# A change to a kernel

A Trainium2 kernel in raw Bass. Each change is traced through the code before it is run; then its result is given, and at the end why.

## The inputs

The reference program's inputs, by name, type and shape:

~~~text
x: float32 [128, 64, 128]
adj: float32 [64, 64]
L0_gnn_w1_loop: float32 [128, 128]
L0_gnn_w1_neigh: float32 [128, 128]
L0_gnn_b1: float32 [128]
L0_gnn_w2_loop: float32 [128, 128]
L0_gnn_w2_neigh: float32 [128, 128]
L0_gnn_b2: float32 [128]
L0_ffn_gate_w: float32 [128, 8]
L0_ffn_gate_b: float32 [8]
L0_ffn_W1: float32 [8, 128, 256]
L0_ffn_b1: float32 [8, 256]
L0_ffn_W2: float32 [8, 256, 128]
L0_ffn_b2: float32 [8, 128]
L1_gnn_W1: float32 [128, 128]
L1_gnn_b1: float32 [128]
L1_gnn_W2: float32 [128, 128]
L1_gnn_b2: float32 [128]
L1_ffn_Wr: float32 [128, 8]
L1_ffn_br: float32 [8]
L1_ffn_W1: float32 [8, 128, 256]
L1_ffn_b1: float32 [8, 256]
L1_ffn_W2: float32 [8, 256, 128]
L1_ffn_b2: float32 [8, 128]
L1_ffn_gamma: float32 [128]
L1_ffn_beta: float32 [128]
~~~

## The kernel

This version passes the check below. Parts that the changes do not touch are left out, as marked.

~~~python
from contextlib import ExitStack
import numpy as np
import concourse.bass as bass
from concourse import mybir
F32 = mybir.dt.float32
BF16 = mybir.dt.bfloat16
ALU = mybir.AluOpType
ACT = mybir.ActivationFunctionType
ET = mybir.EngineType
AX_X = mybir.AxisListType.X
P = 128
GRAPHS, NODES, D = 128, 64, 128
TOKENS = GRAPHS * NODES
BLOCKS = 4
TILE = BLOCKS * P
TILES = TOKENS // TILE
PAIRS = TILES // 2
EXPERTS, HIDDEN = 8, 256
CHUNKS = HIDDEN // P
LN_EPS = 1e-5
CAPACITY = float(-(-TOKENS * 5 // 4 // EXPERTS))
GRAPHS_PER_TILE = TILE // NODES
STEPS = NODES
STEPS_PER_PAIR = STEPS // PAIRS
SECTIONS = 16
ROUNDS = 6
SPAN_LO, SPAN = -0.01, 2.04
TINY_B2 = 1e-36
BIG = 1e18
DEFLATION = 8 * 2.0 ** -24
GROUP = 4
GROUPS = 2 * GRAPHS // GROUP + EXPERTS
RING = 4
AHEAD = 2
SLOTS = GROUPS * GROUP
GCOLS = GROUP * NODES
assert GROUPS % RING == 0 and GRAPHS // GROUP <= GROUPS
CONSTS = {}
# ... lines 39 to 46 left out
KEPT = CONSTS["spread"][0]
N_CONSTS = _at
# ... lines 49 to 51 left out
    def put(name, value):
        a, b = CONSTS[name]
        t[:, a:b] = np.asarray(value, np.float32).reshape(P, b - a)
# ... lines 55 to 79 left out
ORDER_A = [(n, int(i)) for n, i in (item.split(":") for item in """
# ... lines 81 to 88 left out
FRONT = ("stat1", "aggr1", "std1", "inv1", "apply1")
ROUTE = ("rA", "exp", "rB", "gT", "cg")
def walk_a(engine, item, begin=lambda where, it: None):
    def body(it, front, route, first):
        for name, i in ORDER_A:
            if name in FRONT:
                if front:
                    item(name, i, it + 1, False)
            elif name in ROUTE:
                if route:
                    item(name, i, it - 1, False)
            else:
                item(name, i, it, first)
    begin("before", 0)
    for name, i in ORDER_A:
        if name in FRONT:
            item(name, i, 0, True)
    begin("first", 0)
    body(0, True, False, True)
    with engine.Fori(1, PAIRS - 1) as it:
        begin("loop", it)
        body(it, True, True, False)
    begin("last", 0)
    body(PAIRS - 1, False, True, False)
    begin("after", 0)
    for name, i in ORDER_A:
        if name in ROUTE:
            item(name, i, PAIRS - 1, False)
UNITS = [(u, e) for u in (0, 1) for e in range(EXPERTS)]
ROWS_PER_UNIT = NODES // len(UNITS)
def build(nc, x, adj, a0, b0, a1, b1, consts, out):
    ctx = ExitStack()
    with ctx:
        def sb(name, shape, dt=F32):
            return ctx.enter_context(nc.sbuf_tensor(name, shape, dt))
        def sem(name):
            return ctx.enter_context(nc.semaphore(name))
        X = sb("X", [P, TOKENS // P, D])
        XT = sb("XT", [P, TOKENS + GCOLS])
        total_T = sb("total_T", [P, TOKENS + GCOLS])
        gates3 = total_T[0:96, 0:TOKENS // 2].bitcast(BF16)
        W0a, W0b_ = (total_T[:, a:a + EXPERTS * HIDDEN] for a in (TOKENS // 2, TOKENS // 2 + EXPERTS * HIDDEN))
        W0a = W0a.rearrange("p (e f) -> p e f", f=HIDDEN)
        W0b = W0b_.rearrange("p (c e d) -> p c e d", c=CHUNKS, d=D)
        W1 = sb("W1", [P, EXPERTS, 2 * HIDDEN])
        ring = sb("ring", [P, RING, 2 * HIDDEN])
        gw = sb("gw", [P, 6, P])
        b0a = sb("b0a", [P, CHUNKS, EXPERTS])
        b1a = sb("b1a", [P, CHUNKS, EXPERTS])
        b0b = sb("b0b", [96, 3, D], BF16)
# ... lines 139 to 142 left out
        wide = sb("wide", [P, 3 * D + 2 * EXPERTS])
        C = sb("C", [P, KEPT])
        spread = sb("spread", [P, EXPERTS, P], BF16)
        work = [sb(f"work{i}", [P, TILE]) for i in range(12)]
# ... lines 147 to 151 left out
        A, AH_Q = red[:, 0, :], red[:, 1:3, :]
        H = sb("H", [P, P])
# ... lines 154 to 162 left out
        lo = sb("lo", [P, 4])
# ... lines 164 to 176 left out
        split = sb("split", [P, 2 * BLOCKS, 96], BF16)
        V = sb("V", [P, 14, NODES])
        vs = sb("vs", [P, 32])
        means = sb("means", [P, GRAPHS])
        rd = sb("rd", [P, 20, EXPERTS])
        wT = sb("wT", [EXPERTS, GRAPHS])
        sel = sb("sel", [P, 3, EXPERTS])
        by_rank = sb("by_rank", [P, 2, 2])
        in_slot = sb("in_slot", [P, 2, SLOTS])
        slot_gate = sb("slot_gate", [P, SLOTS])
        slot_graph = sb("slot_graph", [1, SLOTS], mybir.dt.int32)
        group_expert = sb("group_expert", [1, GROUPS + AHEAD], mybir.dt.int32)
        mvE = sb("mvE", [P, 2, 2, BLOCKS, 2])
        sdE = sb("sdE", [P, 2, 2, BLOCKS])
        invE = sb("invE", [P, 2, 2, 2, BLOCKS])
        bank = [ctx.enter_context(nc.psum_tensor(f"bank{i}", [P, TILE], F32)) for i in range(8)]
        def const(name):
            a, b = CONSTS[name]
            return C[:, a:b]
# ... lines 196 to 198 left out
        od = out.rearrange("(k g) n d -> (g n) k d", g=P // NODES)
        s = {n: sem(n) for n in (
            "loaded", "x_in", "cleared", "adj_in", "spread_in",
            "prep_pe", "prep_act", "prep_dve", "dve0", "dve1", "dve2", "dve3", "dveA_before", "dveA_first", "dveA_loop", "dveA_last", "dveA_after", "dveB", "dveC", "dveE_first", "dveE_loop", "dveE_last", "phase", "var", "r_exp", "x3",
            "stat1", "aggr1", "std1", "inv1", "apply1", "T1", "G1", "cT1", "cG1", "M1", "relu1", "B1",
            "ctok", "G2", "cG2", "M2", "relu2", "B2", "x1a", "x1b", "stat2", "aggr2", "std2", "inv2",
            "apply2", "T2", "cT2", "logit", "rA", "exp", "rB", "gT", "cg", "h1", "sq", "h2", "fold",
            "fcopy", "turn", "kept_T", "weights", "lo_in", "lo_set",
            "up", "wide_ps", "act", "scaled", "down", "y_sb", "y_ps", "x2", "lo_ps",
            "bias", "started", "x_group", "w_group", "up1", "act1", "scaled1", "down1", "added", "beta1",
            "e_in", "e_T", "e_stat", "e_std", "e_inv", "e_norm", "e_done", "stored0", "stored1",
            "v_pe", "v_dve", "v_act",
# ... lines 211 to 214 left out
        def numbers(engine, table, at, count, largest):
            return nc.values_load_multi_w_load_instructions(
                table[0:1, bass.ds(at, count)], engines=(engine,), min_val=0, max_val=largest,
                skip_runtime_bounds_check_because="the table is clamped to this range")[1]
        def group_x(i):
            return work[8 + i // 2][:, (i % 2) * GCOLS:(i % 2 + 1) * GCOLS]
        def halves(tile):
            return tile[:, 0:GCOLS], tile[:, GCOLS:2 * GCOLS]
        def tile3(ap):
            return ap.rearrange("p (k d) -> p k d", d=D)
        LOADS = 21
        @block.sync
        def _(sp):
            L = s["loaded"]
# ... lines 229 to 250 left out
            for g in range(3):
                sp.dma_start(b0raw[32 * g:32 * g + EXPERTS, 0, :], b0["b2"]).then_inc(L, 16)
            sp.dma_start(b1b[:], b1["b2"]).then_inc(L, 16)
            sp.dma_start(flag[:].rearrange("p k i -> p (k i)"),
                         consts[:, KEPT:N_CONSTS]).then_inc(s["spread_in"], 16)
# ... lines 256 to 262 left out
            for half in (0, 1):
                sp.wait_ge(s[f"stored{half}"], 16 * TILES // 2)
        @block.gpsimd
        def _(pool):
# ... lines 267 to 272 left out
            nc.gpsimd.memset(total_T[:, TOKENS:TOKENS + GCOLS], 0.0)
            nc.gpsimd.memset(b0raw[:], 0.0)
            nc.gpsimd.memset(split[:], 0.0).then_inc(s["cleared"], 1)
            for wa, wb, ba, src in ((W0a, W0b, b0a, b0),
                                    (W1[:, :, 0:HIDDEN], W1[:, :, HIDDEN:2 * HIDDEN]
                                     .rearrange("p e (c d) -> p c e d", d=D), b1a, b1)):
                pool.dma_start(wa, src["W1"].rearrange("e d f -> d e f")).then_inc(s["weights"], 16)
                for c in range(CHUNKS):
                    pool.dma_start(wb[:, c], src["W2"][:, c * P:(c + 1) * P, :].rearrange("e p d -> p e d")) \
                        .then_inc(s["weights"], 16)
                    with nc.allow_non_contiguous_dma("a bias by hidden feature"):
                        pool.dma_start(ba[:, c], src["b1"][:, c * P:(c + 1) * P].rearrange("e p -> p e")) \
                            .then_inc(s["weights"], 16)
            with pool.Fori(0, PAIRS) as it:
                for u in (0, 1):
                    pool.wait_ge(s["cT2"], 2 * it + u + 1)
                    nc.gpsimd.tensor_copy(XT[:, bass.ds((2 * it + u) * TILE, TILE)], work[2 + u][:]) \
                        .then_inc(s["kept_T"], 1)
            pool.wait_ge(s["phase"], 3 * 5)
            beta = wide[:, 2 * D:3 * D]
            with pool.Fori(0, TILES) as t:
                for k in range(BLOCKS):
# ... lines 295 to 297 left out
                last.then_inc(s["beta1"], 1)
            pool.wait_ge(s["phase"], 3 * 6)
            def gather(it):
                for i in range(RING):
                    n = it * RING + i
                    graphs = numbers(ET.Pool, slot_graph, n * GROUP, GROUP, GRAPHS + GROUP - 1)
                    if type(n) is not int:
                        pool.wait_ge(s["up1"], n - RING + 1)
                    for g, graph in enumerate(graphs):
                        last = nc.gpsimd.tensor_copy(group_x(i)[:, g * NODES:(g + 1) * NODES],
                                                     XT[:, bass.ds(graph * NODES, NODES)])
                    last.then_inc(s["x_group"], 1)
# ... lines 310 to 312 left out
        T, G, HB = bank[0:2], bank[2:4], bank[4:6]
        M, E = bank[6], bank[7]
        def end_phase(eng, n):
            eng.drain().then_inc(s["phase"], 1)
            eng.wait_ge(s["phase"], 3 * n)
        @block.tensor
        def _(pe):
            def mm(o, l, r, start=True, stop=True):
                return nc.tensor.matmul(o, l, r, start=start, stop=stop)
            def transposes(dst, src):
                for k in range(BLOCKS):
                    last = nc.tensor.transpose(dst[:, k * P:(k + 1) * P], src[:, k * P:(k + 1) * P], ident)
                return last
            pe.wait_ge(s["loaded"], 16 * LOADS)
            pe.wait_ge(s["adj_in"], 32)
            nc.tensor.transpose(T[0][:, 0:P], adjB[:], ident).then_inc(s["prep_pe"], 1)
# ... lines 329 to 334 left out
            def item(name, i, p, first):
# ... lines 336 to 377 left out
                elif name == "gT":
                    pe.wait_ge(s["rB"], p + 1)
                    if type(p) is int:
                        pe.wait_ge(s["relu2"], 2 * PAIRS)
                    else:
                        pe.wait_ge(s["relu2"], 2 * p + 4)
# ... lines 384 to 391 left out
                elif name == "turn":
                    pe.wait_ge(s["fcopy"], step + 1)
                    mm(E[:, 0:NODES], H[:, 0:1].broadcast_to([P, P]), red[:, 1, :])
                    mm(E[:, 2 * NODES:4 * NODES], H[:], AH_Q).then_inc(s["turn"], 1)
            walk_a(pe, item)
            end_phase(pe, 2)
            def experts(it, Wa, Wb, bias, q, multisect):
                n0 = it * len(UNITS)
                if multisect:
                    pe.wait_ge(s["lo_set"], it + 1)
                    pe.wait_ge(s[q["x2"]], 2 * it + 1)
                    mm(bank[5][:, 0:1], const("twice"), lo[:, 0:1]).then_inc(s["lo_ps"], 1)
                def down(k):
                    u, e = UNITS[k]
                    pe.wait_ge(s[q["scaled"]], n0 + k + 1)
                    for c in range(CHUNKS):
                        last = mm(bank[6 + u][:], Wb[:, c, e, :], work[4 + 2 * (k % 2) + c][:],
                                  start=False, stop=(e == EXPERTS - 1 and c == CHUNKS - 1))
                    if e == EXPERTS - 1:
                        last.then_inc(s[q["down"]], 1)
                def turn(u):
                    pe.wait_ge(s[q["y_sb"]], 2 * it + u + 1)
                    if multisect:
                        pe.wait_ge(s["lo_in"], it + 1)
                    pe.wait_ge(s[q["x2"]], 2 * it + u + 1)
                    transposes(bank[5], work[8 + u]).then_inc(s[q["y_ps"]], 1)
                for k, (u, e) in enumerate(UNITS):
                    if k >= 2:
                        pe.wait_ge(s[q["act"]], n0 + k - 1)
                    cols = bass.ds((2 * it + u) * TILE, TILE)
                    for c in range(CHUNKS):
                        last = mm(bank[2 * (k % 2) + c][:], Wa[:, e, c * P:(c + 1) * P], XT[:, cols])
                    last.then_inc(s[q["up"]], 1)
                    if e == 0:
                        bias(it, u)
                    if k > 0:
                        down(k - 1)
                    if q["wide"]:
                        mm(bank[4][:], spread[0:96, e, :], gates3[:, cols]).then_inc(s["wide_ps"], 1)
                    if k == EXPERTS + 2:
                        turn(0)
                down(len(UNITS) - 1)
                turn(1)
            QB = dict(up="up", act="act", scaled="scaled", down="down", y_sb="y_sb", y_ps="y_ps", x2="x2",
                      wide=True)
            QD = dict(up="up1", act="act1", scaled="scaled1", down="down1", y_sb="y_sb1", y_ps="y_ps1",
                      x2="x3", wide=False)
            def token_bias(it, u):
                for i in range(3):
                    mm(bank[6 + u][:], b0b[:, i, :], gates3[:, bass.ds((2 * it + u) * TILE, TILE)],
                       start=(i == 0), stop=False)
            pe.wait_ge(s["kept_T"], TILES)
            pe.wait_ge(s["weights"], 16 * 2 * (1 + 2 * CHUNKS))
            with pe.Fori(0, ROUNDS + 1) as it:
                experts(it, W0a, W0b, token_bias, QB, True)
            experts(ROUNDS + 1, W0a, W0b, token_bias, QB, False)
            end_phase(pe, 3)
            N = NODES
            q = s["v_pe"]
            def after(n):
                pe.wait_ge(s["v_dve"], n)
            after(1)
            mm(bank[0][:, 0:2 * N], const("upper_half"), V[:, 0:2, :]).then_inc(q, 1)
            mm(bank[1][:, 0:1], ident[:, N - 1:N].broadcast_to([P, P]), probe[:, SECTIONS // 2:SECTIONS // 2 + 1]) \
                .then_inc(q, 1)
# ... lines 457 to 470 left out
            after(9)
            mm(bank[1][:, 0:P], const("twice")[0:N, :], V[0:N, 9:11, :]).then_inc(q, 1)
            after(10)
            nc.tensor.transpose(bank[2][:, 0:P], adjB[:], ident).then_inc(q, 1)
# ... lines 475 to 524 left out
            def up(n, i):
                pe.wait_ge(s["x_group"], n + 1)
                pe.wait_ge(s["w_group"], n + 1)
                if type(n) is not int or n >= 2:
                    pe.wait_ge(s["act1"], n - 1)
                for c in range(CHUNKS):
                    last = mm(halves(bank[i % 2])[c], ring[:, i, c * P:(c + 1) * P], group_x(i))
                last.then_inc(s["up1"], 1)
            def down(n, i):
                pe.wait_ge(s["scaled1"], n + 1)
                if type(n) is not int or n >= 2:
                    pe.wait_ge(s["added"], n - 1)
                for c in range(CHUNKS):
                    last = mm(bank[2 + i % 2][:, 0:GCOLS], ring[:, i, HIDDEN + c * P:HIDDEN + (c + 1) * P],
                              halves(work[2 + i % 2])[c], start=(c == 0), stop=(c == CHUNKS - 1))
                last.then_inc(s["down1"], 1)
            def groups(it, first):
                for i in range(RING):
                    n = it * RING + i
                    up(n, i)
                    if i or not first:
                        down(n - 1, (i - 1) % RING)
# ... lines 547 to 551 left out
            def rows(it, first):
                for half in (0, 1):
                    for u in (0, 1):
                        t = 4 * it + 2 * half + u
                        if not first:
                            pe.wait_ge(s["e_norm"], 2 * it + half - 1)
                        pe.wait_ge(s["e_in"], t + 1)
                        transposes(bank[4 + 2 * half + u], work[8 + 2 * half + u]).then_inc(s["e_T"], 1)
# ... lines 560 to 563 left out
        def _(act):
            def copy(o, i):
                return nc.scalar.activation(o, i, ACT.Copy)
# ... lines 567 to 572 left out
            def item(name, i, p, first):
# ... lines 574 to 611 left out
                elif name == "cT2":
                    act.wait_ge(s["T2"], n)
                    copy(work[2 + i][:], T[i][:]).then_inc(s["cT2"], 1)
                elif name == "exp":
                    act.wait_ge(s["rA"], p + 1)
# ... lines 617 to 626 left out
                elif name == "fcopy":
                    act.wait_ge(s["fold"], step + 1)
                    copy(red[:, 1, :], E[:, NODES:2 * NODES]).then_inc(s["fcopy"], 1)
            walk_a(act, item)
            end_phase(act, 2)
            def experts(it, ba, q):
                n0 = it * len(UNITS)
                for k, (u, e) in enumerate(UNITS):
                    act.wait_ge(s[q["up"]], n0 + k + 1)
                    if k >= 2:
                        act.wait_ge(s[q["scaled"]], n0 + k - 1)
                    for c in range(CHUNKS):
                        last = nc.scalar.activation(work[2 * (k % 2) + c][:], bank[2 * (k % 2) + c][:],
                                                    ACT.Gelu, bias=ba[:, c, e:e + 1])
                    last.then_inc(s[q["act"]], 1)
                    if q["wide"] and k == EXPERTS:
                        leave(it, 0, q)
                if q["wide"]:
                    leave(it, 1, q)
            def leave(it, u, q):
                act.wait_ge(s[q["down"]], 2 * it + u + 1)
                copy(work[8 + u][:], bank[6 + u][:]).then_inc(s[q["y_sb"]], 1)
            QB = dict(up="up", act="act", scaled="scaled", down="down", y_sb="y_sb", wide=True)
            QD = dict(up="up1", act="act1", scaled="scaled1", down="down1", y_sb="y_sb1", wide=False)
            with act.Fori(0, PAIRS) as it:
                experts(it, b0a, QB)
            end_phase(act, 3)
            act.wait_ge(s["v_dve"], SQRT_AT)
            nc.scalar.activation(vs[0:NODES, 1:2], vs[0:NODES, 0:1], ACT.Sqrt).then_inc(s["v_act"], 1)
            end_phase(act, 4)
            with act.Fori(0, PAIRS) as it:
                for what in ("agg", "hid", "xT"):
                    for u in (0, 1):
                        n = 2 * it + u + 1
                        if what == "agg":
# ... lines 662 to 664 left out
                            act.wait_ge(s["c_agg"], n)
                            copy(work[4 + u][:], G[u][:]).then_inc(s["c_aggsb"], 1)
                        elif what == "hid":
                            act.wait_ge(s["c_h"], n)
                            nc.scalar.activation(work[6 + u][:], HB[u][:], ACT.Relu, bias=gb[:, 2:3]) \
                                .then_inc(s["c_hT"], 1)
                        else:
# ... lines 672 to 674 left out
                            act.wait_ge(s["c_xT"], n)
                            copy(XT[:, bass.ds((2 * it + u) * TILE, TILE)], HB[u][:]).then_inc(s["c_xTsb"], 1)
            end_phase(act, 5)
            for k, (o, i) in enumerate(((2, 1), (6, 5), (11, 10))):
                act.wait_ge(s["r_exp"], k + 1)
                nc.scalar.activation(rd[:, o, :], rd[:, i, :], ACT.Exp).then_inc(s["r_act"], 1)
            end_phase(act, 6)
            def weights(expert, i):
                copy(ring[:, i, :].unsqueeze(1), W1[:, bass.ds(expert, 1), :]).then_inc(s["w_group"], 1)
            def groups(it, first):
                for i in range(RING):
                    n = it * RING + i
                    now, _, ahead = numbers(ET.Activation, group_expert, n, AHEAD + 1, EXPERTS - 1)
                    act.wait_ge(s["up1"], n + 1)
                    if not first or n >= 2:
                        act.wait_ge(s["scaled1"], n - 1)
                    for c in range(CHUNKS):
                        last = nc.scalar.activation(halves(work[i % 2])[c], halves(bank[i % 2])[c], ACT.Gelu,
                                                    bias=b1a[:, c, bass.ds(now, 1)])
                    last.then_inc(s["act1"], 1)
                    if not first or n >= RING - AHEAD:
                        act.wait_ge(s["down1"], n + AHEAD - RING + 1)
                    weights(ahead, (i + AHEAD) % RING)
            for i, e in enumerate(numbers(ET.Activation, group_expert, 0, AHEAD, EXPERTS - 1)):
                weights(e, i)
            groups(0, True)
            with act.Fori(1, GROUPS // RING) as it:
                groups(it, False)
            end_phase(act, 7)
            def fixed_place(h, half):
                for u in (0, 1):
                    copy(work[8 + 2 * half + u][:], total_T[:, bass.ds((2 * h + u) * TILE, TILE)]) \
                        .then_inc(s["e_in"], 1)
            def norms(it, first, last_pass):
                for half in (0, 1):
                    h = 2 * it + half
# ... lines 711 to 731 left out
        def _(dve):
            V_ = nc.vector
            class Link:
                def __init__(self, name, it=0, per=0):
                    self.sem, self.base, self.per, self.n = s[name], it * per, per, 0
                def __call__(self, ins):
                    self.n += 1
                    ins.then_inc(self.sem, 1)
                    dve.wait_ge(self.sem, self.base + self.n)
                def done(self):
                    assert not self.per or self.n == self.per, self.n
            def part(link, at=15):
                V_.tensor_copy(hold[:, at:at + 1], const("eps"))
            def norm_stats(link, src, ready, n):
                part(link)
                for k in range(BLOCKS):
                    last = V_.bn_stats(st[:, k, :], src[:, k, :])
                link(last)
                part(link)
                for k in range(BLOCKS):
                    last = V_.bn_aggr(mv[:, k, :], st[:, k, :])
                link(last)
                V_.tensor_copy(r1[:, 2, 0:1], mv[:, 0, 0:1]).then_inc(s[ready], 1)
            def norm_apply(link, dst, src, std, n):
                dve.wait_ge(s[std], n)
                link(V_.reciprocal(sd[:, 1, :], sd[:, 0, :]))
                for k in range(BLOCKS):
                    last = V_.tensor_scalar(dst[:, k, :], src[:, k, :], mv[:, k, 0:1], sd[:, 1, k:k + 1],
                                            ALU.subtract, ALU.mult)
                return last
# ... lines 762 to 781 left out
            V_.tensor_scalar(sd[:, 1, 0:1], vs[:, 3:4], 1e-30, None, ALU.max).then_inc(s["prep_dve"], 1)
# ... lines 783 to 787 left out
            V_.tensor_scalar(work[0][:, 0:P], ident, vs[:, 5:6], None, ALU.mult).then_inc(s["prep_dve"], 1)
# ... lines 789 to 796 left out
            V_.tensor_copy(red[:, 2, :], ident[:, 0:NODES]).then_inc(s["prep_dve"], 1)
            end_phase(dve, 1)
            gate_b = wide[:, 3 * D:3 * D + EXPERTS]
            PB = 2 * BLOCKS
            def by_block(ap):
                return ap.rearrange("p (k e) -> p k e", e=EXPERTS)
            def over_experts(ap):
                return ap.unsqueeze(2).broadcast_to([P, PB, EXPERTS])
# ... lines 805 to 812 left out
            def take_turned():
                return V_.tensor_copy(red[:, 0:3:2, :], E[:, 2 * NODES:4 * NODES]
                                      .rearrange("p (a n) -> p a n", n=NODES))
            def item(name, i, p, first, link):
# ... lines 817 to 850 left out
                elif name == "rA":
                    dve.wait_ge(s["logit"], 2 * p + 2)
                    L = rt[:, 0, :]
# ... lines 854 to 918 left out
            def begin(where, it):
                if where == "loop":
                    links_a["now"] = Link("dveA_loop", it - 1, LINKS_A)
                else:
                    links_a["now"] = Link("dveA_" + where)
            walk_a(dve, lambda name, i, p, first: item(name, i, p, first, links_a["now"]), begin)
            N = NODES
# ... lines 926 to 936 left out
            V_.tensor_copy(dcat[N:P, :], diag[N:P, N - 1::-1]).then_inc(s["x2"], 1)
            end_phase(dve, 2)
            def round_begin(link, it):
                dve.wait_ge(s["lo_ps"], it + 1)
                V_.tensor_copy(lo[:, 0:1], bank[5][:, 0:1]).then_inc(s["lo_in"], 1)
                dve.wait_ge(s["lo_in"], it + 1)
                link(V_.tensor_scalar(probe[:], const("iota"), C[:, bass.ds(CONSTS["widths"][0] + it, 1)],
                                      lo[:, 0:1], ALU.mult, ALU.add))
                link(V_.tensor_tensor(piv[:], probe[:].unsqueeze(1).broadcast_to([P, N, SECTIONS]),
                                      dcat[:].unsqueeze(2).broadcast_to([P, N, SECTIONS]), ALU.subtract))
            def sturm_rows(link, k):
                for i in range(k * ROWS_PER_UNIT, (k + 1) * ROWS_PER_UNIT):
                    if i:
                        link(V_.scalar_tensor_tensor(piv[:, i, :], rec[:, i - 1, :], b2n[:, i - 1:i],
                                                     piv[:, i, :], ALU.mult, ALU.add))
                    link(V_.reciprocal(rec[:, i, :], piv[:, i, :]))
            def round_end(link, it):
                link(V_.tensor_scalar(flag[:], piv[:].rearrange("p i k -> p k i"), 0.0, None, ALU.is_gt))
                link(V_.reduce_sum(cnt[:, 0, :], flag[:], AX_X))
                link(V_.tensor_scalar(cnt[:, 1, :], cnt[:, 0, :], const("which"), 0.0, ALU.is_le, ALU.add,
                                      accum_out=lo[:, 1:2]))
                link(V_.tensor_scalar(lo[:, 2:3], lo[:, 1:2], -1.0, None, ALU.add))
                V_.scalar_tensor_tensor(lo[:, 0:1], lo[:, 2:3], C[:, bass.ds(CONSTS["widths"][0] + it, 1)],
                                        lo[:, 0:1], ALU.mult, ALU.add).then_inc(s["lo_set"], 1)
            def add_tile(it, u):
                xs = X[:, bass.ds((2 * it + u) * BLOCKS, BLOCKS), :]
                dve.wait_ge(s["y_ps"], 2 * it + u + 1)
                V_.tensor_tensor(xs, tile3(bank[5][:]), xs, ALU.add).then_inc(s["x2"], 1)
            def first_experts(it, link, multisect):
                n0 = it * len(UNITS)
                if multisect:
                    round_begin(link, it)
                for k, (u, e) in enumerate(UNITS):
                    dve.wait_ge(s["wide_ps"], n0 + k + 1)
                    dve.wait_ge(s["act"], n0 + k + 1)
                    for c in range(CHUNKS):
                        last = V_.tensor_tensor(work[4 + 2 * (k % 2) + c][:], work[2 * (k % 2) + c][:],
                                                bank[4][:], ALU.mult)
                    last.then_inc(s["scaled"], 1)
                    if multisect:
                        sturm_rows(link, k)
                    if k == EXPERTS + 2:
                        add_tile(it, 0)
                add_tile(it, 1)
                if multisect:
                    round_end(link, it)
            with dve.Fori(0, ROUNDS + 1) as it:
                link = Link("dveB", it, LINKS_B)
                first_experts(it, link, True)
                link.done()
            first_experts(ROUNDS + 1, None, False)
            end_phase(dve, 3)
            link = Link("dve2")
            mid = SECTIONS // 2
            def give(ins):
                ins.then_inc(s["v_dve"], 1)
# ... lines 993 to 995 left out
            F = [flag[0:N, i, :] for i in range(SECTIONS)]
# ... lines 997 to 1051 left out
            I = ident[0:N, 0:N]
# ... lines 1053 to 1115 left out
            def softmax(src, shifted, exped, dst, k, count=EXPERTS):
                link(V_.reduce_max(one[0], src, AX_X))
                V_.tensor_scalar(shifted, src, one[0], None, ALU.subtract).then_inc(s["r_exp"], 1)
                dve.wait_ge(s["r_act"], k)
# ... lines 1120 to 1206 left out
            def scale(n, i):
                gate = slot_gate[:, bass.ds(n * GROUP, GROUP)].unsqueeze(1).unsqueeze(3) \
                    .broadcast_to([P, CHUNKS, GROUP, NODES])
                dve.wait_ge(s["act1"], n + 1)
                V_.tensor_tensor(*(w[:].rearrange("p (c g n) -> p c g n", c=CHUNKS, n=NODES)
                                   for w in (work[2 + i % 2], work[i % 2])), gate, ALU.mult) \
                    .then_inc(s["scaled1"], 1)
            def add(n, i, graphs):
                dve.wait_ge(s["down1"], n + 1)
                if type(n) is not int or n:
                    dve.wait_ge(s["added"], n)
                for g, graph in enumerate(graphs):
                    cols = bass.ds(graph * NODES, NODES)
                    last = V_.tensor_tensor(total_T[:, cols], bank[2 + i % 2][:, g * NODES:(g + 1) * NODES],
                                            total_T[:, cols], ALU.add)
                last.then_inc(s["added"], 1)
            def groups(it, first):
                for i in range(RING):
                    n = it * RING + i
                    if i or not first:
                        graphs = numbers(ET.DVE, slot_graph, (n - 1) * GROUP, GROUP, GRAPHS + GROUP - 1)
                    scale(n, i)
                    if i or not first:
                        add(n - 1, (i - 1) % RING, graphs)
# ... lines 1231 to 1248 left out
            def inverses(h, half, link):
                dve.wait_ge(s["e_std"], h + 1)
                link(V_.reciprocal(invE[:, half, 0], sdE[:, half]))
                V_.scalar_tensor_tensor(invE[:, half, 1], mvE[:, half, :, :, 0], -1.0, invE[:, half, 0],
                                        ALU.mult, ALU.mult).then_inc(s["e_inv"], 1)
            def results(h, half, link):
                dve.wait_ge(s["e_norm"], h + 1)
                res = [tile3(work[2 * half + u][:]) for u in (0, 1)]
                V_.tensor_tensor(res[0], res[0], gamma, ALU.mult)
                link(V_.tensor_tensor(res[1], res[1], gamma, ALU.mult))
                for u in (0, 1):
                    V_.tensor_tensor(res[u], res[u], X[:, bass.ds((2 * h + u) * BLOCKS, BLOCKS), :], ALU.add) \
                        .then_inc(s["e_done"], 1)
            def norms(it, first, link):
                for half in (0, 1):
                    h = 2 * it + half
                    stats(h, half, link)
                    if half or not first:
                        results(h - 1, 1 - half, link)
                    inverses(h, half, link)
# ... lines 1269 to 1275 left out
LINKS_A, LINKS_B, LINKS_C, LINKS_E = 82, 133, 14, 8
SQRT_AT = 2
LAYERS = (
# ... lines 1279 to 1283 left out
def kernel(**inputs):
# ... lines 1285 to 1288 left out
    def given(name, array):
        arrays[name] = np.ascontiguousarray(array)
        return nc.dram_tensor(name, arrays[name].shape, F32, kind="ExternalInput").ap()
# ... lines 1292 to 1295 left out
    out = nc.dram_tensor("out", (GRAPHS, NODES, D), F32, kind="ExternalOutput").ap()
# ... lines 1297 to 1299 left out
~~~

## The check

Each version is built for the chip and then run in the instruction-level simulator with its race detector on. The run must end, and the outputs must be finite and agree with the reference within bounds. A version can fail by a data race, a semaphore race, a deadlock, NaN or inf, wrong values, a read of memory that it has not written, or a refusal by the build. The simulator fills memory that was never written with NaN and refuses most reads of bytes that still belong to an earlier tile.

## Change 1, to the kernel above

~~~diff
--- before.py
+++ after.py
@@ -3,6 +3,7 @@
 import concourse.bass as bass
 from concourse import mybir
 F32 = mybir.dt.float32
+F32R = mybir.dt.float32r
 BF16 = mybir.dt.bfloat16
 ALU = mybir.AluOpType
 ACT = mybir.ActivationFunctionType
@@ -130,8 +131,24 @@
         W0a, W0b_ = (total_T[:, a:a + EXPERTS * HIDDEN] for a in (TOKENS // 2, TOKENS // 2 + EXPERTS * HIDDEN))
         W0a = W0a.rearrange("p (e f) -> p e f", f=HIDDEN)
         W0b = W0b_.rearrange("p (c e d) -> p c e d", c=CHUNKS, d=D)
+        with ExitStack() as of_stage_b:
+            def part_r(name, shape):
+                return of_stage_b.enter_context(nc.sbuf_tensor(name, shape, F32R))[:]
+            W0a_hi, W0a_lo = (part_r(f"W0a_{name}", [P, EXPERTS, HIDDEN]) for name in ("hi", "lo"))
+            W0b_hi, W0b_lo = (part_r(f"W0b_{name}", [P, EXPERTS, D]) for name in ("hi", "lo"))
+            x_hi, x_lo, h_hi, h_lo = ([part_r(f"{name}{i}", [P, TILE]) for i in (0, 1)]
+                                      for name in ("x_hi", "x_lo", "h_hi", "h_lo"))
         W1 = sb("W1", [P, EXPERTS, 2 * HIDDEN])
         ring = sb("ring", [P, RING, 2 * HIDDEN])
+        in_slot = sb("in_slot", [P, 2, SLOTS])
+        slot_gate = sb("slot_gate", [P, SLOTS])
+        means = sb("means", [P, GRAPHS])
+        rd = sb("rd", [P, 20, EXPERTS])
+        slot_graph = sb("slot_graph", [1, SLOTS], mybir.dt.int32)
+        group_expert = sb("group_expert", [1, GROUPS + AHEAD], mybir.dt.int32)
+        rest = 2 * EXPERTS * (HIDDEN + D) + 8 * TILE \
+            - (EXPERTS + RING) * 2 * HIDDEN - 4 * SLOTS - (GROUPS + AHEAD) - GRAPHS - 20 * EXPERTS
+        sb("unused", [P, rest])
         gw = sb("gw", [P, 6, P])
         b0a = sb("b0a", [P, CHUNKS, EXPERTS])
         b1a = sb("b1a", [P, CHUNKS, EXPERTS])
@@ -177,15 +194,9 @@
         split = sb("split", [P, 2 * BLOCKS, 96], BF16)
         V = sb("V", [P, 14, NODES])
         vs = sb("vs", [P, 32])
-        means = sb("means", [P, GRAPHS])
-        rd = sb("rd", [P, 20, EXPERTS])
         wT = sb("wT", [EXPERTS, GRAPHS])
         sel = sb("sel", [P, 3, EXPERTS])
         by_rank = sb("by_rank", [P, 2, 2])
-        in_slot = sb("in_slot", [P, 2, SLOTS])
-        slot_gate = sb("slot_gate", [P, SLOTS])
-        slot_graph = sb("slot_graph", [1, SLOTS], mybir.dt.int32)
-        group_expert = sb("group_expert", [1, GROUPS + AHEAD], mybir.dt.int32)
         mvE = sb("mvE", [P, 2, 2, BLOCKS, 2])
         sdE = sb("sdE", [P, 2, 2, BLOCKS])
         invE = sb("invE", [P, 2, 2, 2, BLOCKS])
@@ -199,12 +210,13 @@
         od = out.rearrange("(k g) n d -> (g n) k d", g=P // NODES)
         s = {n: sem(n) for n in (
             "loaded", "x_in", "cleared", "adj_in", "spread_in",
-            "prep_pe", "prep_act", "prep_dve", "dve0", "dve1", "dve2", "dve3", "dveA_before", "dveA_first", "dveA_loop", "dveA_last", "dveA_after", "dveB", "dveC", "dveE_first", "dveE_loop", "dveE_last", "phase", "var", "r_exp", "x3",
+            "prep_pe", "prep_act", "prep_dve", "dve0", "dve1", "dve2", "dve3", "dveA_before", "dveA_first", "dveA_loop", "dveA_last", "dveA_after", "dveB_first", "dveB_loop", "dveC", "dveE_first", "dveE_loop", "dveE_last", "phase", "var", "r_exp", "x3",
             "stat1", "aggr1", "std1", "inv1", "apply1", "T1", "G1", "cT1", "cG1", "M1", "relu1", "B1",
             "ctok", "G2", "cG2", "M2", "relu2", "B2", "x1a", "x1b", "stat2", "aggr2", "std2", "inv2",
             "apply2", "T2", "cT2", "logit", "rA", "exp", "rB", "gT", "cg", "h1", "sq", "h2", "fold",
             "fcopy", "turn", "kept_T", "weights", "lo_in", "lo_set",
-            "up", "wide_ps", "act", "scaled", "down", "y_sb", "y_ps", "x2", "lo_ps",
+            "up", "wide_ps", "act", "scaled0", "scaled", "down", "y_sb", "y_ps", "x2", "lo_ps",
+            "W0_split", "x_hi", "x_lo", "h_hi", "h_lo", "weights1",
             "bias", "started", "x_group", "w_group", "up1", "act1", "scaled1", "down1", "added", "beta1",
             "e_in", "e_T", "e_stat", "e_std", "e_inv", "e_norm", "e_done", "stored0", "stored1",
             "v_pe", "v_dve", "v_act",
@@ -273,21 +285,49 @@
             nc.gpsimd.memset(total_T[:, TOKENS:TOKENS + GCOLS], 0.0)
             nc.gpsimd.memset(b0raw[:], 0.0)
             nc.gpsimd.memset(split[:], 0.0).then_inc(s["cleared"], 1)
-            for wa, wb, ba, src in ((W0a, W0b, b0a, b0),
-                                    (W1[:, :, 0:HIDDEN], W1[:, :, HIDDEN:2 * HIDDEN]
-                                     .rearrange("p e (c d) -> p c e d", d=D), b1a, b1)):
-                pool.dma_start(wa, src["W1"].rearrange("e d f -> d e f")).then_inc(s["weights"], 16)
+            def load_experts(wa, wb, ba, src, loaded):
+                pool.dma_start(wa, src["W1"].rearrange("e d f -> d e f")).then_inc(loaded, 16)
                 for c in range(CHUNKS):
                     pool.dma_start(wb[:, c], src["W2"][:, c * P:(c + 1) * P, :].rearrange("e p d -> p e d")) \
-                        .then_inc(s["weights"], 16)
+                        .then_inc(loaded, 16)
                     with nc.allow_non_contiguous_dma("a bias by hidden feature"):
                         pool.dma_start(ba[:, c], src["b1"][:, c * P:(c + 1) * P].rearrange("e p -> p e")) \
-                            .then_inc(s["weights"], 16)
+                            .then_inc(loaded, 16)
+            load_experts(W0a, W0b, b0a, b0, s["weights"])
+            pool.wait_ge(s["weights"], 16 * (1 + 2 * CHUNKS))
+            for hi, full in ((W0a_hi, W0a), (W0b_hi, W0b[:, 0])):
+                nc.gpsimd.tensor_copy(hi, full).then_inc(s["W0_split"], 1)
+            pool.wait_ge(s["W0_split"], 2)
+            for hi, low, full in ((W0a_hi, W0a_lo, W0a), (W0b_hi, W0b_lo, W0b[:, 0])):
+                nc.gpsimd.tensor_tensor(low, full, hi.bitcast(F32), ALU.subtract) \
+                    .then_inc(s["W0_split"], 1)
             with pool.Fori(0, PAIRS) as it:
                 for u in (0, 1):
                     pool.wait_ge(s["cT2"], 2 * it + u + 1)
                     nc.gpsimd.tensor_copy(XT[:, bass.ds((2 * it + u) * TILE, TILE)], work[2 + u][:]) \
                         .then_inc(s["kept_T"], 1)
+            def x_low(t, u):
+                pool.wait_ge(s["x_hi"], t + 1)
+                nc.gpsimd.tensor_tensor(x_lo[u], XT[:, bass.ds(t * TILE, TILE)], x_hi[u].bitcast(F32),
+                                        ALU.subtract).then_inc(s["x_lo"], 1)
+            def low_parts(it, last_pass):
+                for k in range(len(UNITS)):
+                    n = it * len(UNITS) + k
+                    pool.wait_ge(s["h_hi"], n + 1)
+                    nc.gpsimd.tensor_tensor(h_lo[k % 2], work[4 + 2 * (k % 2)][:],
+                                            h_hi[k % 2].bitcast(F32), ALU.subtract).then_inc(s["h_lo"], 1)
+                    if k == 1:
+                        x_low(2 * it + 1, 1)
+                    if k == EXPERTS + 1 and not last_pass:
+                        x_low(2 * it + 2, 0)
+            pool.wait_ge(s["kept_T"], TILES)
+            x_low(0, 0)
+            with pool.Fori(0, PAIRS - 1) as it:
+                low_parts(it, False)
+            low_parts(PAIRS - 1, True)
+            pool.wait_ge(s["phase"], 3 * 3)
+            load_experts(W1[:, :, 0:HIDDEN], W1[:, :, HIDDEN:2 * HIDDEN]
+                         .rearrange("p e (c d) -> p c e d", d=D), b1a, b1, s["weights1"])
             pool.wait_ge(s["phase"], 3 * 5)
             beta = wide[:, 2 * D:3 * D]
             with pool.Fori(0, TILES) as t:
@@ -395,56 +435,75 @@
                     mm(E[:, 2 * NODES:4 * NODES], H[:], AH_Q).then_inc(s["turn"], 1)
             walk_a(pe, item)
             end_phase(pe, 2)
-            def experts(it, Wa, Wb, bias, q, multisect):
-                n0 = it * len(UNITS)
-                if multisect:
-                    pe.wait_ge(s["lo_set"], it + 1)
-                    pe.wait_ge(s[q["x2"]], 2 * it + 1)
-                    mm(bank[5][:, 0:1], const("twice"), lo[:, 0:1]).then_inc(s["lo_ps"], 1)
-                def down(k):
-                    u, e = UNITS[k]
-                    pe.wait_ge(s[q["scaled"]], n0 + k + 1)
-                    for c in range(CHUNKS):
-                        last = mm(bank[6 + u][:], Wb[:, c, e, :], work[4 + 2 * (k % 2) + c][:],
-                                  start=False, stop=(e == EXPERTS - 1 and c == CHUNKS - 1))
-                    if e == EXPERTS - 1:
-                        last.then_inc(s[q["down"]], 1)
-                def turn(u):
-                    pe.wait_ge(s[q["y_sb"]], 2 * it + u + 1)
-                    if multisect:
-                        pe.wait_ge(s["lo_in"], it + 1)
-                    pe.wait_ge(s[q["x2"]], 2 * it + u + 1)
-                    transposes(bank[5], work[8 + u]).then_inc(s[q["y_ps"]], 1)
-                for k, (u, e) in enumerate(UNITS):
-                    if k >= 2:
-                        pe.wait_ge(s[q["act"]], n0 + k - 1)
-                    cols = bass.ds((2 * it + u) * TILE, TILE)
-                    for c in range(CHUNKS):
-                        last = mm(bank[2 * (k % 2) + c][:], Wa[:, e, c * P:(c + 1) * P], XT[:, cols])
-                    last.then_inc(s[q["up"]], 1)
-                    if e == 0:
-                        bias(it, u)
-                    if k > 0:
-                        down(k - 1)
-                    if q["wide"]:
-                        mm(bank[4][:], spread[0:96, e, :], gates3[:, cols]).then_inc(s["wide_ps"], 1)
-                    if k == EXPERTS + 2:
-                        turn(0)
-                down(len(UNITS) - 1)
-                turn(1)
-            QB = dict(up="up", act="act", scaled="scaled", down="down", y_sb="y_sb", y_ps="y_ps", x2="x2",
-                      wide=True)
-            QD = dict(up="up1", act="act1", scaled="scaled1", down="down1", y_sb="y_sb1", y_ps="y_ps1",
-                      x2="x3", wide=False)
-            def token_bias(it, u):
-                for i in range(3):
-                    mm(bank[6 + u][:], b0b[:, i, :], gates3[:, bass.ds((2 * it + u) * TILE, TILE)],
-                       start=(i == 0), stop=False)
+            def split_product(o, w_hi, w_lo, r_hi, r_lo, start, stop):
+                mm(o, w_hi, r_hi, start=start, stop=False)
+                mm(o, w_lo, r_hi, start=False, stop=False)
+                return mm(o, w_hi, r_lo, start=False, stop=stop)
+            def up_b(it, k):
+                u, e = UNITS[k]
+                n = it * len(UNITS) + k
+                if type(n) is not int or n >= 2:
+                    pe.wait_ge(s["act"], n - 1)
+                if e == 0:
+                    pe.wait_ge(s["x_lo"], 2 * it + u + 1)
+                for c in range(CHUNKS):
+                    cs = slice(c * P, (c + 1) * P)
+                    last = split_product(bank[2 * (k % 2) + c][:], W0a_hi[:, e, cs],
+                                         W0a_lo[:, e, cs], x_hi[u], x_lo[u], True, True)
+                last.then_inc(s["up"], 1)
+                if e == 0:
+                    for i in range(3):
+                        mm(bank[6 + u][:], b0b[:, i, :], gates3[:, bass.ds((2 * it + u) * TILE, TILE)],
+                           start=(i == 0), stop=False)
+            def down_second(it, k):
+                u, e = UNITS[k]
+                pe.wait_ge(s["scaled"], it * len(UNITS) + k + 1)
+                mm(bank[6 + u][:], W0b[:, 1, e, :], work[5 + 2 * (k % 2)][:], start=False, stop=False)
+            def down_first(it, k):
+                u, e = UNITS[k]
+                pe.wait_ge(s["h_lo"], it * len(UNITS) + k + 1)
+                last = split_product(bank[6 + u][:], W0b_hi[:, e, :], W0b_lo[:, e, :],
+                                     h_hi[k % 2], h_lo[k % 2], False, e == EXPERTS - 1)
+                if e == EXPERTS - 1:
+                    last.then_inc(s["down"], 1)
+            def turn_b(it, u):
+                pe.wait_ge(s["y_sb"], 2 * it + u + 1)
+                pe.wait_ge(s["x2"], 2 * it + u + 1)
+                transposes(bank[5], work[8 + u]).then_inc(s["y_ps"], 1)
+            def lower_ends(it, before):
+                pe.wait_ge(s["lo_set"], it + 1)
+                pe.wait_ge(s["x2"], 2 * it if before else 1)
+                mm(bank[5][:, 0:1], const("twice"), lo[:, 0:1]).then_inc(s["lo_ps"], 1)
+            def experts(it, before, multisect):
+                K = len(UNITS)
+                for k in range(K):
+                    up_b(it, k)
+                    if k or before:
+                        down_second(*((it, k - 1) if k else (it - 1, K - 1)))
+                    mm(bank[4][:], spread[0:96, UNITS[k][1], :],
+                       gates3[:, bass.ds((2 * it + UNITS[k][0]) * TILE, TILE)]).then_inc(s["wide_ps"], 1)
+                    if k >= 2 or before:
+                        down_first(*((it, k - 2) if k >= 2 else (it - 1, K + k - 2)))
+                    if k == 0 and multisect:
+                        lower_ends(it, before)
+                    if k == 4 and before:
+                        if multisect:
+                            pe.wait_ge(s["lo_in"], it + 1)
+                        turn_b(it - 1, 1)
+                    if k == EXPERTS + 4:
+                        if multisect:
+                            pe.wait_ge(s["lo_in"], it + 1)
+                        turn_b(it, 0)
             pe.wait_ge(s["kept_T"], TILES)
-            pe.wait_ge(s["weights"], 16 * 2 * (1 + 2 * CHUNKS))
-            with pe.Fori(0, ROUNDS + 1) as it:
-                experts(it, W0a, W0b, token_bias, QB, True)
-            experts(ROUNDS + 1, W0a, W0b, token_bias, QB, False)
+            pe.wait_ge(s["W0_split"], 4)
+            experts(0, False, True)
+            with pe.Fori(1, ROUNDS + 1) as it:
+                experts(it, True, True)
+            experts(ROUNDS + 1, True, False)
+            down_second(PAIRS - 1, len(UNITS) - 1)
+            down_first(PAIRS - 1, len(UNITS) - 2)
+            down_first(PAIRS - 1, len(UNITS) - 1)
+            turn_b(PAIRS - 1, 1)
             end_phase(pe, 3)
             N = NODES
             q = s["v_pe"]
@@ -629,27 +688,42 @@
                     copy(red[:, 1, :], E[:, NODES:2 * NODES]).then_inc(s["fcopy"], 1)
             walk_a(act, item)
             end_phase(act, 2)
-            def experts(it, ba, q):
-                n0 = it * len(UNITS)
+            def x_high(t, u):
+                copy(x_hi[u], XT[:, bass.ds(t * TILE, TILE)]).then_inc(s["x_hi"], 1)
+            def high(n, k):
+                act.wait_ge(s["scaled0"], n + 1)
+                copy(h_hi[k % 2], work[4 + 2 * (k % 2)][:]).then_inc(s["h_hi"], 1)
+            def leave(it, u):
+                act.wait_ge(s["down"], 2 * it + u + 1)
+                copy(work[8 + u][:], bank[6 + u][:]).then_inc(s["y_sb"], 1)
+            def experts(it, before, last_pass):
                 for k, (u, e) in enumerate(UNITS):
-                    act.wait_ge(s[q["up"]], n0 + k + 1)
-                    if k >= 2:
-                        act.wait_ge(s[q["scaled"]], n0 + k - 1)
+                    n = it * len(UNITS) + k
+                    act.wait_ge(s["up"], n + 1)
+                    if type(n) is not int or n >= 2:
+                        act.wait_ge(s["scaled"], n - 1)
                     for c in range(CHUNKS):
                         last = nc.scalar.activation(work[2 * (k % 2) + c][:], bank[2 * (k % 2) + c][:],
-                                                    ACT.Gelu, bias=ba[:, c, e:e + 1])
-                    last.then_inc(s[q["act"]], 1)
-                    if q["wide"] and k == EXPERTS:
-                        leave(it, 0, q)
-                if q["wide"]:
-                    leave(it, 1, q)
-            def leave(it, u, q):
-                act.wait_ge(s[q["down"]], 2 * it + u + 1)
-                copy(work[8 + u][:], bank[6 + u][:]).then_inc(s[q["y_sb"]], 1)
-            QB = dict(up="up", act="act", scaled="scaled", down="down", y_sb="y_sb", wide=True)
-            QD = dict(up="up1", act="act1", scaled="scaled1", down="down1", y_sb="y_sb1", wide=False)
-            with act.Fori(0, PAIRS) as it:
-                experts(it, b0a, QB)
+                                                    ACT.Gelu, bias=b0a[:, c, e:e + 1])
+                    last.then_inc(s["act"], 1)
+                    if k or before:
+                        high(n - 1, k - 1)
+                    if k == 2:
+                        x_high(2 * it + 1, 1)
+                        if before:
+                            leave(it - 1, 1)
+                    if k == EXPERTS + 2:
+                        if not last_pass:
+                            x_high(2 * it + 2, 0)
+                        leave(it, 0)
+            act.wait_ge(s["kept_T"], TILES)
+            x_high(0, 0)
+            experts(0, False, False)
+            with act.Fori(1, PAIRS - 1) as it:
+                experts(it, True, False)
+            experts(PAIRS - 1, True, True)
+            high(PAIRS * len(UNITS) - 1, len(UNITS) - 1)
+            leave(PAIRS - 1, 1)
             end_phase(act, 3)
             act.wait_ge(s["v_dve"], SQRT_AT)
             nc.scalar.activation(vs[0:NODES, 1:2], vs[0:NODES, 0:1], ACT.Sqrt).then_inc(s["v_act"], 1)
@@ -695,6 +769,7 @@
                     if not first or n >= RING - AHEAD:
                         act.wait_ge(s["down1"], n + AHEAD - RING + 1)
                     weights(ahead, (i + AHEAD) % RING)
+            act.wait_ge(s["weights1"], 16 * (1 + 2 * CHUNKS))
             for i, e in enumerate(numbers(ET.Activation, group_expert, 0, AHEAD, EXPERTS - 1)):
                 weights(e, i)
             groups(0, True)
@@ -962,29 +1037,33 @@
                 xs = X[:, bass.ds((2 * it + u) * BLOCKS, BLOCKS), :]
                 dve.wait_ge(s["y_ps"], 2 * it + u + 1)
                 V_.tensor_tensor(xs, tile3(bank[5][:]), xs, ALU.add).then_inc(s["x2"], 1)
-            def first_experts(it, link, multisect):
-                n0 = it * len(UNITS)
-                if multisect:
-                    round_begin(link, it)
+            def first_experts(it, link, before, multisect):
                 for k, (u, e) in enumerate(UNITS):
-                    dve.wait_ge(s["wide_ps"], n0 + k + 1)
-                    dve.wait_ge(s["act"], n0 + k + 1)
+                    n = it * len(UNITS) + k
+                    dve.wait_ge(s["wide_ps"], n + 1)
+                    dve.wait_ge(s["act"], n + 1)
+                    if type(n) is not int or n >= 2:
+                        dve.wait_ge(s["h_lo"], n - 1)
                     for c in range(CHUNKS):
-                        last = V_.tensor_tensor(work[4 + 2 * (k % 2) + c][:], work[2 * (k % 2) + c][:],
-                                                bank[4][:], ALU.mult)
-                    last.then_inc(s["scaled"], 1)
+                        V_.tensor_tensor(work[4 + 2 * (k % 2) + c][:], work[2 * (k % 2) + c][:],
+                                         bank[4][:], ALU.mult).then_inc(s[("scaled0", "scaled")[c]], 1)
                     if multisect:
+                        if k == 0:
+                            round_begin(link, it)
                         sturm_rows(link, k)
-                    if k == EXPERTS + 2:
+                    if k == 5 and before:
+                        add_tile(it - 1, 1)
+                    if k == EXPERTS + 5:
                         add_tile(it, 0)
-                add_tile(it, 1)
                 if multisect:
                     round_end(link, it)
-            with dve.Fori(0, ROUNDS + 1) as it:
-                link = Link("dveB", it, LINKS_B)
-                first_experts(it, link, True)
+            first_experts(0, Link("dveB_first"), False, True)
+            with dve.Fori(1, ROUNDS + 1) as it:
+                link = Link("dveB_loop", it - 1, LINKS_B)
+                first_experts(it, link, True, True)
                 link.done()
-            first_experts(ROUNDS + 1, None, False)
+            first_experts(ROUNDS + 1, None, True, False)
+            add_tile(PAIRS - 1, 1)
             end_phase(dve, 3)
             link = Link("dve2")
             mid = SECTIONS // 2
~~~

### Trace

1. The hunks in order.
 - `F32R` is added.
 - `W0a_hi/lo`, `W0b_hi/lo`, `x_hi/lo`, `h_hi/lo` are allocated and freed. `W1`, `ring`, `in_slot`, `slot_gate`, `means`, `rd`, `slot_graph`, `group_expert` and `unused` then take their place.
 - Semaphores: `dveB` becomes `dveB_first` and `dveB_loop`; `scaled0`, `W0_split`, `x_hi`, `x_lo`, `h_hi`, `h_lo` and `weights1` are new.
 - Pool: splits W0, makes low parts `x_lo[u]` and `h_lo[k % 2]`, and loads W1 after phase 3.
 - PE: three-product matmuls into banks 0-3 and 6-7, `down_second` one unit behind and `down_first` two behind, second transpose deferred.
 - ACT: high copies `x_hi[u]`, `h_hi[k % 2]` and deferred `leave`; a wait on `weights1`.
 - DVE: `scaled0`/`scaled` per chunk, a wait on `h_lo`, moved `add_tile`, peeled first round.

2. Overlay size. Stage B parts: 2*8*256 + 2*8*128 + 8*512 = 10240 words. GROUPS = 72 and SLOTS = 288, so the replacements take 4096 + 2048 + 1152 + 74 + 128 + 160 = 7658, and `rest` = 2582. The total is 10240 words, and any padding only moves `gw` further away. Growth is about 10 KiB, and the full total cannot be formed because allocations are left out.

3. Overlay time. W1 is loaded after `pool.wait_ge(s["phase"], 3 * 3)`, when PE, ACT and DVE have drained stage B. Pool's own writes were waited for by PE through `h_lo`, `x_lo` and `W0_split`. Printed `ring` writes come after `end_phase(act, 6)`. Writers of `means` and of the slot tables are partly left out. `weights1` receives 1 + 2*2 = 5 DMAs, matching `16 * (1 + 2 * CHUNKS)`, and the wait covers `b1a` too.

4. W0 split. Pool waits for `weights` 80, copies both highs, waits for `W0_split` 2, subtracts and reaches 4. PE waits for 4. Shapes agree: `W0b[:, 0]` and `W0b_hi` are both [P, 8, 128]. GpSimd touches SBUF only. Each F32R operand is written in F32R by a copy or subtraction, and matmul pairs are F32R with F32R. Nothing refuses this on the printed lines.

5. Accumulation in banks 6 and 7. At k = 0 the bias opens bank 6; `down_second(0)` comes at k = 1 and `down_first(0)` at k = 2. For u = 0 the last product is `down_first(7)` at k = 9, which increments `down`. Bank 7 opens at k = 8, after `turn_b(it - 1, 1)` at k = 4 waited for `y_sb`, so its old sum was copied out. Bank 6 reopens after `turn_b(it, 0)` at k = 12 waited for `y_sb`. Both close.

6. Bank 4 and the odd work tiles. `wide(k)` follows `down_second(k - 1)`, which waited for `scaled` of k - 1, so DVE has read bank 4. DVE overwrites `work[5 + 2 * (k % 2)]` after `wide_ps` of k, and PE order puts that after `down_second(k - 2)`; the TensorE page of the Trainium skill says matmuls start and complete in program order. The even tiles are covered by `dve.wait_ge(s["h_lo"], n - 1)`, since pool's reading followed ACT's.

7. x parts. `x_high(2 * it + 2, 0)` sits at ACT k = 10, after `up` of k = 10, beyond the last use of `x_hi[0]` at k = 7. `x_high(2 * it + 1, 1)` at k = 2 comes after the previous pass's k = 15. `x_low` waits for `x_hi` each time. Counts in pass 3: pool waits for 8 and PE waits at u = 1 for `x_lo` 8. They agree.

8. Can the deferred waits lock? In pass it, `lower_ends` waits for `lo_set` it + 1, from the previous `round_end`, and for `x2` 2*it, which the initial 1 plus 2*it - 1 adds supply by k = 13 of the previous pass. DVE then does `round_begin` at k = 0. PE at k = 4 waits for `y_sb` 2*it, given by ACT at k = 2, whose `down` comes from PE at k = 1. DVE takes the result at k = 5. No cycle appears. Links per round: 2 + 127 + 4 = 133, equal to `LINKS_B`.

9. `h_hi[m % 2]` is overwritten by `high(m)`. Has PE finished `down_first(m - 2)`? PE step m is `up(m)`, `down_second(m - 1)`, `wide(m)`, `down_first(m - 2)`. The wait `act.wait_ge(s["scaled0"], n + 1)` leads back only to `wide(m)`, which precedes that read. Inside the loop, `high(m)` runs in ACT step m + 1, after waiting for `up` m + 2. `up(m + 1)` follows `down_first(m - 2)` on PE. For m = 5, `up(6)` follows `down_first(3)`. At a pass boundary, m = 15, `up(16)` follows `down_first(13)`. Steady state closes by that extra wait.

10. The last trip has no step m + 1. PAIRS = 8, so there are 128 units. After `experts(PAIRS - 1, True, True)` ACT runs `high(PAIRS * len(UNITS) - 1, len(UNITS) - 1)`, that is m = 127, writing `h_hi[1]`. ACT's newest `up` wait is 128, met by `up(127)` at the start of PE step 127. It then waits for `scaled0` 128. DVE gives that after `wide_ps` 128, `act` 128 and `h_lo` 126. PE issues `wide(127)` and only then `down_first(it, 13)`, unit 125, whose `split_product` reads `h_hi[1]` and `h_lo[1]`.

11. Is there another edge from that read to the write? `down_first(125)` carries no increment, since e = 5. PE's wait for `h_lo` 126 orders pool before PE, not PE before ACT. DVE's last `y_ps` wait in the pass is at k = 13, met by the transpose at PE step 12. ACT's `leave(PAIRS - 1, 1)` comes after the copy. Nothing orders the three matmuls of unit 125 before the copy of unit 127. Pool's `h_lo(127)` then writes `h_lo[1]`, ordered only behind `h_hi` 128, so it has the same gap against the third matmul.

12. Unit 126: `high(126)` runs in ACT step 127 after `up(127)`, which follows `down_first(124)`; closed. The gap is confined to the final peeled unit.

13. Ranking. Stage B counts, banks and deadlock checks close on the printed lines. The one fault found is the missing order at the end of stage B: ACT's write of `h_hi[1]` and pool's write of `h_lo[1]` for unit 127 against PE's reads for unit 125. In practice the DVE multiply may delay the write past the read, but no semaphore makes it so, and a race detector works from ordering. The forecast is a data race in SBUF.

Verdict before the run: it fails with a data race (chance of passing: 10 in 100).

### Result

The version failed with a data race.

~~~text
RaceCondition: Single-core race (core 0)
WRITE(h_hi1) without proper synchronization with prior op READ(h_hi1) which is PE instruction #2287, but this WRITE is only synchronized with PE instructions through #2285.
Prior Instruction I-1976 :  PE Matmult out=[dt.float32@bank7_set:[[512, 128], [1, 512]]] in=[dt.float32r@h_hi1_set:[[512, 128], [1, 512]], dt.float32r@W0b_lo_set+640:[[1024, 128], [1, 128]]] start_tensor_calc=False stop_tensor_calc=False tile_size=(128, 128) tile_position=(0, 0) 
Current Instruction I-3143 : ACT Activation wait:S[scaled0]>=128 out=[dt.float32r@h_hi1_set:[[512, 128], [1, 512]]] in=[dt.float32@work6_set:[[512, 128], [1, 512]], 0, 1, 0] func=ActivationFunctionType.Copy  update:S[h_hi]++1
~~~

## Trying a fix

Steps 10 and 11 found it: #2287 is unit 125's `W0b_lo` matmul reading `h_hi1`; ACT's `scaled0` 128 reaches PE only through #2285. A repair must put both parts' reads before the write. Issuing `down_first` before `wide_ps` does so for every unit, without another semaphore.

~~~diff
--- before.py
+++ after.py
@@ -481,8 +481,8 @@
                     if k or before:
                         down_second(*((it, k - 1) if k else (it - 1, K - 1)))
+                    if k >= 2 or before:
+                        down_first(*((it, k - 2) if k >= 2 else (it - 1, K + k - 2)))
                     mm(bank[4][:], spread[0:96, UNITS[k][1], :],
                        gates3[:, bass.ds((2 * it + UNITS[k][0]) * TILE, TILE)]).then_inc(s["wide_ps"], 1)
-                    if k >= 2 or before:
-                        down_first(*((it, k - 2) if k >= 2 else (it - 1, K + k - 2)))
                     if k == 0 and multisect:
                         lower_ends(it, before)
~~~

`wide_ps` 128 now follows unit 125's reads, so `scaled0` 128 orders ACT's write behind them, and `h_hi` 128 does so for pool. The new risk is a deadlock, but `h_lo` of unit k - 2 needs only `wide_ps` of that unit and `up` of unit k - 1, both already issued. No count changes. What remains is a second fault in the overlay or the left-out lines. Chance of passing: 83 in 100.

The patched version passed the check.

The run confirms that the detector finds the race gone and that no deadlock follows; no chip was used. The patch cures the fault, but orders every step where only the last lacked an edge: each wide matmul, apart from the first two of stage B, now waits for `h_lo` of unit k - 2. The forecast's "needs only" is false: that `h_lo` also needs earlier counts, such as `scaled` of unit k - 3. An increment on the last product of unit 125, with a wait for it before ACT's final `high`, would be narrower. A wait alone would not do, since no printed count rises after those reads and before that copy. This was not run.

## Why change 1 failed

The deciding rule is on the TensorE page of the Trainium skill: matmuls start and complete in program order. A completion count therefore covers the matmuls issued before it and none issued after it. Before the change, `down(k - 1)` stood before the wide matmul of step k and read the work tiles directly, so `wide_ps` covered every read of the tiles that DVE wrote next.

On a chip nothing orders the pair either. Whether the copy would ever overtake the matmuls, behind a DVE multiply that also waits for `h_lo` 126, was not run, so harm is unclear.

The trace in hindsight. Step 10 decided it, and step 11 excluded the other edges. Recounted: 10240, 7658 and 2582 words, 133 links, the `x2` supply of 2*it, `scaled0` 128 and `h_lo` 126 all hold. The second gap of step 11, pool's `h_lo[1]` write against the third product, is closed in the patched version too: pool waits for `h_hi` 128, which now follows that product through `wide_ps` 128. The pass supports the closures of steps 2 to 8 in the simulator, including step 3, which rested partly on left-out writers of `means` and the slot tables. It does not test the closures of steps 9 and 12, because the patch orders every reuse itself; those rest on the printed waits, and the report of the first run names only the final copy.

To carry over. When a pipelined loop is peeled, check each buffer reuse in the final unit separately. A wait that protected it only because the next unit's work followed the read may no longer exist there.
